# A change to a kernel

A Trainium2 kernel in raw Bass. Each change is traced through the code before it is run; then its result is given, and at the end why.

## The inputs

From the reference program:

~~~python
kernel_name = 'mk_gnn_ffn_d4_gnn_r16_f70b1a'
~~~

The reference program's inputs, by name, type and shape:

~~~text
x: float32 [3125, 256]
src: int32 [103125]
dst: int32 [103125]
edge_attr_64: float32 [103125, 64]
edge_type_8: int32 [103125]
edge_weight: float32 [103125]
node_type_4: int32 [3125]
L0_gnn_w: float32 [256, 256]
L0_gnn_b: float32 [256]
L0_ffn_sW1: float32 [256, 256]
L0_ffn_sb1: float32 [256]
L0_ffn_sW2: float32 [256, 128]
L0_ffn_sb2: float32 [128]
L0_ffn_sW3: float32 [128, 256]
L0_ffn_sb3: float32 [256]
L0_ffn_eW1: float32 [4, 256, 128]
L0_ffn_eb1: float32 [4, 128]
L0_ffn_eW2: float32 [4, 128, 64]
L0_ffn_eb2: float32 [4, 64]
L0_ffn_eW3: float32 [4, 64, 256]
L0_ffn_eb3: float32 [4, 256]
L0_ffn_gW: float32 [256, 4]
L0_ffn_gb: float32 [4]
L1_gnn_k_linears: float32 [4, 256, 256]
L1_gnn_q_linears: float32 [4, 256, 256]
L1_gnn_v_linears: float32 [4, 256, 256]
L1_gnn_a_linears: float32 [4, 256, 256]
L1_gnn_relation_att: float32 [8, 4, 64, 64]
L1_gnn_relation_msg: float32 [8, 4, 64, 64]
L1_gnn_relation_pri: float32 [8, 4]
L1_gnn_skip: float32 [4]
L1_ffn_gamma: float32 [256]
L1_ffn_beta: float32 [256]
L1_ffn_Wr: float32 [256, 8]
L1_ffn_br: float32 [8]
L1_ffn_W1: float32 [8, 256, 512]
L1_ffn_b1: float32 [8, 512]
L1_ffn_W2: float32 [8, 512, 256]
L1_ffn_b2: float32 [8, 256]
L2_gnn_Wq: float32 [256, 256]
L2_gnn_Wk: float32 [256, 256]
L2_gnn_Wv: float32 [256, 256]
L2_gnn_W1: float32 [64, 256]
L2_gnn_b1: float32 [256]
L2_gnn_W2: float32 [256, 8]
L2_gnn_b2: float32 [8]
L2_gnn_Wo: float32 [256, 256]
L2_gnn_bo: float32 [256]
L2_ffn_Wr: float32 [256, 8]
L2_ffn_br: float32 [8]
L2_ffn_ln_g: float32 [8, 256]
L2_ffn_ln_b: float32 [8, 256]
L2_ffn_W1: float32 [8, 256, 1024]
L2_ffn_b1: float32 [8, 1024]
L2_ffn_W2: float32 [8, 1024, 256]
L2_ffn_b2: float32 [8, 256]
L3_gnn_W: float32 [256, 256]
L3_gnn_a_src: float32 [256]
L3_gnn_a_dst: float32 [256]
L3_gnn_bias: float32 [256]
L3_ffn_Wr: float32 [256, 8]
L3_ffn_br: float32 [8]
L3_ffn_W1: float32 [8, 256, 256]
L3_ffn_b1: float32 [8, 256]
L3_ffn_g1: float32 [8, 256]
L3_ffn_be1: float32 [8, 256]
L3_ffn_m1: float32 [8, 256]
L3_ffn_v1: float32 [8, 256]
L3_ffn_W2: float32 [8, 256, 256]
L3_ffn_b2: float32 [8, 256]
L3_ffn_g2: float32 [8, 256]
L3_ffn_be2: float32 [8, 256]
L3_ffn_m2: float32 [8, 256]
L3_ffn_v2: float32 [8, 256]
L3_ffn_Wo: float32 [8, 256, 256]
L3_ffn_bo: float32 [8, 256]
~~~

## The kernel

This version passes the check below. Parts that the changes do not touch are left out, as marked.

~~~python
from contextlib import ExitStack
import numpy as np
import concourse.bass as bass
from concourse import mybir
F32 = mybir.dt.float32
BF16 = mybir.dt.bfloat16
I32 = mybir.dt.int32
ACT = mybir.ActivationFunctionType
ALU = mybir.AluOpType
AX = mybir.AxisListType
P = 128
NODES, EDGES, D = 3125, 103125, 256
# ... lines 13 to 16 left out
CHUNKS = -(-EDGES // P)
EPAD = CHUNKS * P
# ... lines 19 to 40 left out
EDGE_ROWS = -(-CHUNKS // P)
# ... lines 42 to 62 left out
    def sb(self, name, shape, dt=F32):
        return self.stack.enter_context(self.nc.sbuf_tensor(self._name(name), shape, dt))
    def ps(self, name, shape, dt=F32):
        return self.stack.enter_context(self.nc.psum_tensor(self._name(name), shape, dt))
    def sem(self, name):
        s = self.nc.alloc_semaphore(self._name(name))
        self.sems.append(s)
        return s
class Chain:
    def __init__(self, eng, sem):
        self.eng, self.sem, self.n, self.base = eng, sem, 0, 0
# ... lines 74 to 77 left out
def setup(k):
    nc = k.nc
    k.x = nc.alloc_sbuf_tensor("x_res", [P, TILES, D], F32)
    k.ident = nc.alloc_sbuf_tensor("ident", [P, P], F32)
# ... lines 82 to 97 left out
        k.weight = lanes.sb("edge_w", [P, CHUNKS])
# ... lines 99 to 101 left out
def edge_records(k, records):
    nc, a = k.nc, k.a
    R = EDGE_ROWS
    spans = [(r, r * P, min(P, CHUNKS - r * P)) for r in range(R)]
    with k.phase() as ph:
# ... lines 107 to 110 left out
        turned = [ph.ps(f"turned{r}", [P, 512]) for r in range(R)]
        type_in, loaded, made, typed = (ph.sem(n) for n in ("type_in", "loaded", "made", "typed"))
        full, filled, stored, padded = (ph.sem(n) for n in ("full", "filled", "stored", "padded"))
        with nc.Block() as block:
            @block.sync
            def _(sp):
                sp.dma_start(etype[:, :], a["etype_lanes"]).then_inc(type_in, 16)
                for n, row in enumerate((a["src_row"], a["dst_rows"].rearrange("p i -> (p i)").rearrange("(o e) -> o e", o=1))):
                    for r, c, m in spans:
                        sp.dma_start(ends[0:m, r, n, :], row[:, c * P:(c + m) * P].rearrange("o (c e) -> (o c) e", e=P)
                                     ).then_inc(loaded, 16)
                sp.wait_ge(padded, 2)
                sp.dma_start(records[0:1, :], outer[0:1, :]).then_inc(stored, 16)
                sp.dma_start(records[1 + EPAD:1 + EPAD + P, :], outer[:, :]).then_inc(stored, 16)
# ... lines 125 to 128 left out
                sp.wait_ge(stored, 16 * (2 + R))
            @block.gpsimd
            def _(pool):
                pool.memset(outer[:, :], 0).then_inc(padded, 1)
                pool.wait_ge(padded, 1)
                pool.memset(outer[:, 1:2], NO_NODE).then_inc(padded, 1)
                pool.memset(fields[:, :, :, :], 0).then_inc(made, 1)
            @block.vector
            def _(dve):
                dve.wait_ge(type_in, 16)
                dve.tensor_copy(etype_f[:, :], etype[:, :]).then_inc(typed, 1)
                dve.wait_ge(loaded, 32 * R)
                dve.wait_ge(made, 1)
# ... lines 142 to 148 left out
            def _(pe):
                pe.wait_ge(typed, 1)
                for r, c, m in spans:
                    pe.transpose(turned[r][0:m, 0:P], etype_f[:, c:c + m], k.ident[:, :]).then_inc(full, 1)
def align_edges(k):
    nc, a = k.nc, k.a
    Q, T = SLOT_ROWS, TILES
# ... lines 156 to 161 left out
    with k.phase() as ph:
# ... lines 163 to 180 left out
        turned = [ph.ps(f"turned{q}", [P, 512]) for q in range(4)]
        consts, counted, summed, chained = (ph.sem(n) for n in ("consts", "counted", "summed", "chained"))
        placed, gathered, unpacked = ph.sem("placed"), ph.sem("gathered"), ph.sem("unpacked")
        tabled, loaded, rowed = (ph.sem(n) for n in ("tabled", "loaded", "rowed"))
        full, copied = ph.sem("full"), ph.sem("copied")
        with nc.Block() as block:
            @block.gpsimd
            def _(pool):
                pool.memset(ones[:, :], 1.0).then_inc(consts, 1)
                pool.memset(ones_c[:, :], 1.0).then_inc(consts, 1)
                pool.iota(chunk[:, :], [[1, Q]], base=0, channel_multiplier=Q,
                          allow_small_or_imprecise_dtypes=True).then_inc(consts, 1)
                pool.wait_ge(placed, 1)
                for q in range(Q):
                    pool.indirect_dma_start(
                        out=records[:, q, :, :].rearrange("p e f -> p (e f)"), out_offset=None, in_=edge_record,
                        in_offset=bass.IndirectOffsetOnAxis(ap=start_i[:, q:q + 1], axis=0)).then_inc(gathered, 16)
            @block.vector
            def _(dve):
# ... lines 200 to 254 left out
                for n in range(2):
                    for q in range(Q):
                        m = n * Q + q
                        dve.wait_ge(full, m + 1)
                        dve.tensor_copy(indices[:, n, q::Q], turned[m % 4][:, 0:SLOTS // Q]).then_inc(copied, 1)
                dve.wait_ge(copied, 2 * Q)
                dve.tensor_copy(k.slot_index[:, :], indices[:, 1, :])
                B = SLOT_BATCH
# ... lines 263 to 276 left out
            def _(pe):
                pe.wait_ge(counted, 1)
                pe.matmul(total[:, 0:T], ones[:, :], below[:, :], start=True, stop=True).then_inc(summed, 1)
                pe.wait_ge(unpacked, 1)
                for n, rows in enumerate((src, typed)):
                    for q in range(Q):
                        m = n * Q + q
                        if m >= 4:
                            pe.wait_ge(copied, m - 3)
                        pe.transpose(turned[m % 4][:, 0:P], rows[:, q, :], k.ident[:, :]).then_inc(full, 1)
            @block.sync
            def _(sp):
# ... lines 289 to 292 left out
                sp.dma_start(k.slot_tile[0:1, :], tile_dram[:, 0:SLOTS // RUN]).then_inc(loaded, 16)
# ... lines 294 to 306 left out
                sp.wait_ge(loaded, 16)
# ... lines 308 to 314 left out
WINDOWS = -(-(CHUNKS + NODE_GROUPS) // WINDOW_UNITS)
UNITS = WINDOWS * WINDOW_UNITS
# ... lines 317 to 320 left out
BLOCK_SLOTS = (BLOCK_WINDOWS - 1) * WINDOW_UNITS + WINDOW_SLOTS
GROUP_SLOTS = UNITS + BLOCK_SLOTS - CHUNKS + WINDOW_SLOTS
def edge_units(k, ph, lane_b, key_b, unit_w, places, evicts, bases):
    nc, a = k.nc, k.a
    R, N = EDGE_ROWS, UNITS
    Q = 4
    W = -(-N // Q)
    spans = [(r, r * P, min(P, CHUNKS + 1 - r * P)) for r in range(R)]
    parts = [(q, q * W, min(W, N - q * W)) for q in range(Q)]
# ... lines 330 to 336 stand in the diff
        ints, lane, key = inner.sb("ints", [P, R, P], I32), inner.sb("lane", [P, R, P]), inner.sb("key", [P, R, P])
        limit, limit_i = inner.sb("limit", [P, 2, R]), inner.sb("limit_i", [P, 2, R], I32)
        shift = inner.sb("chunk_shift", [P, R])
        chosen = inner.sb("chosen", [P, R, N])
        group, slot = inner.sb("group", [1, 1 + N]), inner.sb("slot", [1, WINDOWS, WINDOW_UNITS])
        base, block = inner.sb("base", [1, padded]), inner.sb("block_base", [1, 1 + BLOCKS])
        offset, carry = inner.sb("offset", [1, BLOCKS, BLOCK_WINDOWS]), inner.sb("carry", [1, BLOCKS, BLOCK_WINDOWS])
        sizes = ((0, NODES_EACH), (1, SLOT_COLS))
        lane_ps = [inner.ps(f"lane{q}", [P, 512]) for q in range(Q)]
        key_ps = [inner.ps(f"key{q}", [P, 512]) for q in range(Q)]
# ... lines 347 to 352 stand in the diff
                rows = (a["src_row"], a["dst_rows"].rearrange("p i -> (p i)").rearrange("(o e) -> o e", o=1))
                sp.wait_ge(made, 3)
                for n, row in enumerate(rows):
                    for r, c, m in spans:
# ... lines 357 to 366 stand in the diff
                        "o (c e) -> (o c) e", e=P)).then_inc(loaded, 16)
            @body.gpsimd
            def _(pool):
                pool.memset(ends[:, R - 1, :, :], NO_NODE).then_inc(made, 1)
                pool.memset(ends[:, 0, 2, :], 0).then_inc(made, 1)
                pool.memset(weight[:, R - 1, :], 0.0).then_inc(made, 1)
                pool.iota(chunk[:, :], [[P, R]], base=0, channel_multiplier=1,
                          allow_small_or_imprecise_dtypes=True).then_inc(made, 1)
                pool.iota(numbers[:, :], [[1, N]], base=0, channel_multiplier=0,
                          allow_small_or_imprecise_dtypes=True).then_inc(made, 1)
            @body.vector
# ... lines 378 to 384 stand in the diff
                step(dve.tensor_copy(dstf[:, :, :], ends[:, :, 1, :]))
                step(dve.tensor_copy(limit[:, 1, :], dstf[:, :, P - 1]))
                step(dve.tensor_scalar(limit[:, :, :], limit[:, :, :], float(NODES - 1), None, ALU.min))
                step(dve.tensor_scalar(limit[:, :, :], limit[:, :, :], float(FIFTH), None, ALU.mult))
                step(dve.tensor_copy(limit_i[:, :, :], limit[:, :, :]))
                step(dve.tensor_scalar(limit_i[:, :, :], limit_i[:, :, :], FIFTH_BITS, None, ALU.logical_shift_right))
                step(dve.tensor_copy(limit[:, :, :], limit_i[:, :, :]))
                step(dve.tensor_tensor(limit[:, :, :], limit[:, :, :], chunk[:, :].unsqueeze(1).to_broadcast([P, 2, R]), ALU.add))
                step(dve.tensor_scalar(limit[:, 1, :], limit[:, 1, :], 1.0, None, ALU.add))
                step(dve.tensor_scalar(shift[:, :], chunk[:, :], float(CHUNKS), 2.0 * N, ALU.is_ge, ALU.mult))
# ... lines 395 to 399 left out
                step(dve.tensor_tensor(key[:, :, :], key[:, :, :], shift[:, :].unsqueeze(2).to_broadcast([P, R, P]), ALU.add))
                dve.sem_inc(valued, 1)
                for r, c, m in spans:
# ... lines 403 to 408 left out
                for q, at, n in parts:
                    dve.scalar_tensor_tensor(key_b[:, at:at + n], numbers[:, at:at + n], -float(PAIR_ROWS),
                                             key_ps[q][:, 0:n], ALU.mult, ALU.add).then_inc(keyed, 1)
# ... lines 412 to 432 left out
                    every = (slice(0, 1),) + (slice(None),) * (len(rows.shape) - 1)
                    step(dve.tensor_scalar(rows[every], rows[every], 0.0, None, ALU.max))
                by_window = "o b j -> o (b j)"
                for n, size in sizes:
                    dve.tensor_scalar(evicts[0:1, :, n, :], offset[0:1, :, :], float(size), None, ALU.mult)
                    dve.tensor_scalar(bases[0:1, :, n], block[0:1, 1:], float((NODES_EACH, 1)[n]), None, ALU.mult)
                    step(dve.tensor_scalar(places[0:1, :, WINDOW_UNITS + n], carry[0:1, :, :].rearrange(by_window)[:, 0:WINDOWS],
                                           float(size), None, ALU.mult))
                dve.wait_ge(weighed, 1)
# ... lines 442 to 449 stand in the diff
                    for values, out in ((lane, lane_ps), (key, key_ps)):
                        for q, at, n in parts:
                            ins = pe.matmul(out[q][:, 0:n], values[0:m, r, :], chosen[0:m, r, at:at + n],
                                            start=r == 0, stop=r == R - 1)
                ins.then_inc(summed, 1)
                for q, at, n in parts:
                    pe.wait_ge(taken, q + 1)
                    for r, c, m in spans:
                        ins = pe.matmul(lane_ps[q][0:1, 0:n], chunk[0:m, r:r + 1], chosen[0:m, r, at:at + n],
                                        start=r == 0, stop=r == R - 1)
                ins.then_inc(counted, 1)
                for q, at, n in parts:
                    pe.wait_ge(keyed, q + 1)
                    for r, c, m in spans:
                        ins = pe.matmul(key_ps[q][:, 0:n], weight[0:m, r, :], chosen[0:m, r, at:at + n],
                                        start=r == 0, stop=r == R - 1)
                ins.then_inc(weighed, 1)
def edge_matrices(k):
    nc = k.nc
    U, C, E, W = WINDOW_UNITS, PAIR_ROWS, NODES_EACH, WINDOW_SLOTS
    k.counts = nc.dram_tensor("edge_counts", [P, TILES, GROUP_SLOTS * E], F32, kind="Internal").ap()
    k.pair_weights = nc.dram_tensor("pair_weights", [C, GROUP_SLOTS, P], F32, kind="Internal").ap()
    with k.phase() as ph:
# ... lines 473 to 485 left out
        made, lanes_hot, keys_hot, lanes_wide, keys_weighed = (
            ph.sem(n) for n in ("made", "lanes_hot", "keys_hot", "lanes_wide", "keys_weighed"))
# ... lines 488 to 490 left out
        with nc.Block() as block:
            @block.gpsimd
            def _(pool):
                pool.memset(none[:, :], 0.0).then_inc(made, 1)
                pool.memset(count_stage[:, :, :, :], 0.0).then_inc(made, 1)
                for w in range(WINDOWS):
                    shape = [P, U, C]
                    pool.wait_ge(keys_hot, w + 1)
                    pool.tensor_tensor(key_w[:, w % 2, :, :], hot_key[:, w % 2, :, :],
                                       unit_w[:, w * U:(w + 1) * U].unsqueeze(2).to_broadcast(shape), ALU.mult
                                       ).then_inc(keys_weighed, 1)
            @block.vector
            def _(dve):
                dve.tensor_copy(iota_b[:, :], k.lane_iota[:, :]).then_inc(made, 1)
                dve.memset(weight_stage[:, :, :], 0.0).then_inc(made, 1)
                for window in (count_ps, weight_ps):
                    dve.memset(window[:, :, :], 0.0).then_inc(made, 1)
                dve.wait_ge(made, 6)
# ... lines 509 to 517 left out
            def _(pe):
# ... lines 519 to 527 left out
                pe.wait_ge(made, 6)
# ... lines 529 to 558 left out
            def _(act):
                regs = [[act.alloc_register(ph._name(f"evict{n}_{j}")) for j in range(BLOCK_WINDOWS)] for n in range(2)]
                def widen(w):
                    act.wait_ge(lanes_hot, w + 1)
                    act.activation(lane_f[:, w % 2, :, :], hot_lane[:, w % 2, :, :], ACT.Copy).then_inc(lanes_wide, 1)
                act.wait_ge(made, 6)
                widen(0)
                for w in range(WINDOWS):
# ... lines 567 to 578 left out
                    act.activation(out, counted.rearrange("p g (e s) -> p s g e", s=TILES), ACT.Copy).then_inc(count_kept, 1)
# ... lines 580 to 585 left out
                    act.activation(weight_stage[0:C, b % 2, bass.ds(at, W * P)],
                                   weight_ps[0:C, :, :].rearrange("p b c -> p (b c)"), ACT.Copy).then_inc(weight_kept, 1)
# ... lines 588 to 619 left out
class EdgeMLP:
    def __init__(self, k, ph):
# ... lines 622 to 634 left out
        self.padded = ph.sem("edge_padded")
    def load_weights(self, sp):
# ... lines 637 to 640 left out
        sp.wait_ge(self.padded, 2)
# ... lines 642 to 644 left out
    def pad_weights(self, pool):
        pool.memset(self.w2[:, :, :], 0.0).then_inc(self.padded, 1)
        pool.memset(self.b2[:, :], 0.0).then_inc(self.padded, 1)
# ... lines 648 to 683 left out
def edge_tables(k):
    nc, a = k.nc, k.a
    with k.phase() as ph:
        loaded, made, chained = ph.sem("loaded"), ph.sem("made"), ph.sem("chained")
# ... lines 688 to 702 left out
        with nc.Block() as block:
            @block.sync
            def _(sp):
                sp.dma_start(k.dst[:, :], a["dst_lanes"]).then_inc(loaded, 16)
                sp.dma_start(k.weight[:, :], a["weight_lanes"]).then_inc(loaded, 16)
                sp.dma_start(k.src[:, :], a["src_lanes"]).then_inc(loaded, 16)
                sp.dma_start(k.x[:, :, :], a["x_lanes"]).then_inc(x_in, 16)
                sp.wait_ge(x_in, 16)
            @block.gpsimd
            def _(pool):
                pool.memset(k.ident[:, :], 0.0).then_inc(made, 1)
                pool.iota(k.lane_iota[:, :], [[1, P]], base=0, channel_multiplier=0,
                          allow_small_or_imprecise_dtypes=True).then_inc(made, 1)
                pool.iota(k.lane_col[:, :], [[0, 1]], base=0, channel_multiplier=1,
                          allow_small_or_imprecise_dtypes=True).then_inc(made, 1)
                pool.wait_ge(made, 3)
                pool.affine_select(out=k.ident[:, :], in_=k.ident[:, :], compare_op=ALU.not_equal, fill=1.0,
                                   base=0, pattern=[[-1, P]], channel_multiplier=1).then_inc(made, 1)
                pool.memset(zeros[:, :], 0.0).then_inc(zeroed, 1)
                pool.wait_ge(zeroed, 1)
                pool.dma_start(k.edge_bias[:, EPAD:EPAD + P], zeros[:, :]).then_inc(tail_cleared, 16)
                pool.wait_ge(tail_cleared, 16)
            @block.vector
            def _(dve):
                step = Chain(dve, chained)
                dve.wait_ge(loaded, 48)
                dve.wait_ge(made, 3)
# ... lines 730 to 759 left out
                dve.wait_ge(made, 4)
                dve.tensor_copy(deg[:, :], deg[:, :]).then_inc(made, 1)
                dve.wait_ge(made, 6)
                step(dve.tensor_tensor(k.dinv[:, :], k.dinv[:, :], has[:, :], ALU.mult))
            @block.scalar
            def _(act):
                act.wait_ge(made, 5)
                act.activation(k.dinv[:, :], deg[:, :], ACT.Sqrt).then_inc(made, 1)
# ... lines 768 to 786 left out
def node_tiles(k, ph, src, width, load, rhs, evacuate, store=None, stores=0, xT=None, links=0,
# ... lines 788 to 793 left out
    turned = [ph.ps(f"turned{i}", [P, 512]) for i in range(8 - 3 * banks)]
# ... lines 795 to 801 left out
    with nc.Block() as block:
        @block.sync
        def _(sp):
            weights_count.append(load(sp, weights_in))
            if store:
                with sp.Fori(0, bodies) as i:
                    for u in range(UNROLL):
                        t = i * UNROLL + u
                        sp.wait_ge(product_out, t + 2)
                        store(sp, t, stage[:, u, :], stored[u])
                for u in range(UNROLL):
                    sp.wait_ge(stored[u], 16 * stores * bodies)
# ... lines 814 to 829 left out
            def _(pool):
                with pool.Fori(0, bodies) as i:
                    for u in range(UNROLL):
                        t = i * UNROLL + u
                        pool.wait_ge(ringT_full, t + 1)
                        pool.tensor_copy(xT[:, :, bass.ds(t * P, P)], ringT[:, u, :, :]).then_inc(kept, 1)
        @block.tensor
        def _(pe):
            pe.wait_ge(weights_in, weights_count[0])
            with pe.Fori(0, bodies) as i:
                for u in range(UNROLL):
                    t = i * UNROLL + u
                    pe.wait_ge(ring_full, t + 1)
                    pe.wait_ge(ringT_full, i * UNROLL + max(0, u - len(turned) + 1))
# ... lines 844 to 872 left out
def normal_tiles(k, ph, src, xn, width, load, rhs, evacuate, store=None, stores=0, xT=None, links=0,
# ... lines 874 to 876 left out
    N = 1 if again is None else 2
# ... lines 878 to 883 left out
    turned = [ph.ps(f"turned{i}", [P, 512]) for i in range(8 - 3 * banks)]
# ... lines 885 to 899 left out
    with nc.Block() as block:
        @block.sync
        def _(sp):
            weights_count.append(load(sp, weights_in))
            if affine:
                for n in range(2):
                    sp.dma_start(gb[:, n, :], affine[n].to_broadcast([P, D])).then_inc(affine_in, 16)
            if store:
                for t in range(TILES):
                    sp.wait_ge(product_out, t + 1)
                    store(sp, t, stage[:, t % U, :], stored[t % U])
                for u in range(U):
                    sp.wait_ge(stored[u], 16 * stores * G)
# ... lines 913 to 961 left out
            def _(pool):
                pool.wait_ge(affine_in, 32)
                for g in range(G):
                    pool.wait_ge(normal[1], (g + 1) * U)
                    pool.tensor_tensor(xn[:, span(g), :], xn[:, span(g), :],
                                       gb[:, 0, :].unsqueeze(1).to_broadcast([P, U, D]), ALU.mult).then_inc(gained, 1)
        @block.tensor
        def _(pe):
            pe.wait_ge(weights_in, weights_count[0])
            for g in range(G):
                for t in tiles_of(g):
# ... lines 973 to 976 left out
                    if t >= len(turned):
                        pe.wait_ge(ringT_full, t - len(turned) + 1)
# ... lines 979 to 1058 left out
    RING, S, E = 6, STEP_NODES, NODES_EACH
# ... lines 1060 to 1102 left out
            def _(pool):
                mlp.pad_weights(pool)
            @block.scalar
            def _(act):
                act.sem_inc(mlp.h_out, HIDDEN_BANKS)
                act.sem_inc(mlp.r_out, 1)
                act.wait_ge(mlp.w_in, 16 * (4 + JOBS))
                for b in range(BATCHES):
                    for col in range(2):
                        for kk in range(KK):
                            mlp.activate(act, b, col, kk)
                    mlp.keep(act, b, b % 2)
# ... lines 1115 to 1177 left out
def gate_weights(k, logits, gates, experts, kind, bias=None, chosen=None):
# ... lines 1179 to 1182 left out
    with k.phase() as ph:
# ... lines 1184 to 1188 left out
        loaded, consts, chained, exps, exp_in = (ph.sem(n) for n in ("loaded", "consts", "chained", "exps", "exp_in"))
        n_exp = {"softmax": 1, "top2": 1, "top2_of_softmax": 2, "top2_renormalized": 1}[kind]
        with nc.Block() as block:
            @block.sync
            def _(sp):
                sp.dma_start(br[:, :], bias.to_broadcast([P, E])).then_inc(loaded, 16)
            @block.gpsimd
            def _(pool):
                pool.memset(low[:, :, :], 1.0).then_inc(consts, 1)
                pool.wait_ge(consts, 1)
                pool.affine_select(out=low[:, :, :], in_=low[:, :, :], compare_op=ALU.is_gt, fill=0.0,
                                   base=0, pattern=[[1, E], [-1, E]], channel_multiplier=0).then_inc(consts, 1)
            @block.scalar
            def _(act):
                for n in range(n_exp):
                    act.wait_ge(exp_in, n + 1)
                    act.activation(work[:, :, :], work[:, :, :], ACT.Exp).then_inc(exps, 1)
            @block.vector
            def _(dve):
# ... lines 1208 to 1218 left out
                dve.wait_ge(loaded, 16)
# ... lines 1220 to 1306 left out
            def _(sp):
                if E > 2:
                    with sp.Fori(1, E // 2) as pair:
                        for s in range(2):
                            e = pair * 2 + s
                            sp.wait_ge(out_full, e * TILES)
                            ahead.load(sp, e, s)
# ... lines 1314 to 1444 left out
            def _(sp):
                sp.dma_start(d.nodes.rearrange("(t p) d -> p t d", p=P), xn[:, :, :]).then_inc(nodes_stored, 16)
                sp.dma_start(d.out_bias[:, :, :], out_bias.rearrange("o (e d) -> o e d", e=E).to_broadcast([P, E, D])
                             ).then_inc(d.second_part_in, 16)
                for e in range(E):
                    sp.dma_start(d.second_part[:, e, :], second_part[e, :, :]).then_inc(d.second_part_in, 16)
                sp.wait_ge(nodes_stored, 16)
# ... lines 1452 to 1543 left out
def expert_blocks(k, d, first_part):
    nc = k.nc
    E, C, H, NB = d.experts, d.chunks, d.hidden, d.blocks
    UNITS = 4
    AHEAD = C + UNITS - 1
    with k.phase() as ph:
# ... lines 1550 to 1554 left out
        t_ps = ph.ps("turned", [P, KK, BLOCK])
# ... lines 1556 to 1560 left out
        turned, xT_full, loading = ph.sem("turned"), ph.sem("xT_full"), ph.sem("loading")
# ... lines 1562 to 1571 left out
        with nc.Block() as block:
            @block.sync
            def _(sp):
                reg = sp.alloc_register(ph._name("expert"))
                def load(s, u, turn, left):
                    sp.wait_ge(unit_out, s * C + (UNITS - 1))
                    sp.sem_inc(loading, 1)
                    e = expert_of(sp, reg, s)
                    sp.dma_start(w1[:, u, :], first_part[bass.ds(e, 1), :, :].rearrange("o p c -> (o p) c")
                                 ).then_inc(w1_in[u], 16)
                blocks(sp, load)
            @block.gpsimd
            def _(pool):
                def gather(s):
                    if s > 1:
                        pool.wait_ge(turned, s - 1)
# ... lines 1588 to 1645 left out
            def _(act):
                act.sem_inc(unit_out, AHEAD)
                def hidden(s, u, turn, left):
                    act.wait_ge(out_full, s * 2 + 2)
                    for c in range(C):
                        act.wait_ge(unit_full, s * C + (c + 1))
                        act.activation(hid[:, u, c, :], units[c % UNITS][:, 0:BLOCK], ACT.Gelu,
                                       bias=w1[:, u, d.bias_at + c:d.bias_at + c + 1]).then_inc(unit_out, 1)
                blocks(act, hidden)
# ... lines 1655 to 1695 left out
            def _(sp):
                load(sp, 0)
            @block.scalar
            def _(act):
                load(act, 1)
            @block.vector
            def _(dve):
                for g in range(GROUPS):
                    dve.wait_ge(got_in[g], 16 * 2)
                    for n in range(2):
                        if n == 1:
                            dve.wait_ge(added, (2 * g + 1) * UNROLL)
                        for t in range(g * UNROLL, (g + 1) * UNROLL):
                            xt = k.x[:, t, :]
                            dve.scalar_tensor_tensor(xt, got[:, n, t, :], d.gates[:, n, t:t + 1], xt, ALU.mult, ALU.add
                                                     ).then_inc(added, 1)
# ... lines 1712 to 1726 left out
def load_small(k, pairs):
    with k.phase() as ph:
        loaded = ph.sem("loaded")
        with k.nc.Block() as block:
            @block.sync
            def _(sp):
                for dst, src in pairs:
                    sp.dma_start(dst, src).then_inc(loaded, 16)
                sp.wait_ge(loaded, 16 * len(pairs))
def attention_pass(k, table, qs, heads, sums, bias=None):
    nc = k.nc
    H, B, HD, NB, U = heads, SLOT_BATCH, D // heads, SLOT_BATCHES, SLOT_UNIT
    W, R, E = H * (HD + 1), B * H, U * P
# ... lines 1740 to 1744 left out
    with k.phase() as ph:
# ... lines 1746 to 1761 left out
        bank = ph.ps("small", [P, 512])
# ... lines 1763 to 1795 left out
        with nc.Block() as block:
# ... lines 1797 to 1925 left out
            def _(pe):
# ... lines 1927 to 1981 left out
                def turn_ends(t):
# ... lines 1983 to 1985 left out
                    pe.transpose(ends_ps[:, R:2 * R], top[:, 0:1], k.ident[0:R, 0:R]).then_inc(ends_full, 1)
# ... lines 1987 to 2060 left out
            def _(dve):
# ... lines 2062 to 2076 left out
                dve.tensor_scalar(minus_ident[:, :], k.ident[:, :], -1.0, None, ALU.mult).then_inc(cleared, 1)
# ... lines 2078 to 2091 left out
                def reduce(t, n, made=GROUPS // 2):
                    b = number(t)
                    dve.wait_ge(q_out, b * GROUPS + (n * (GROUPS // 2) + made + QUERY_BANKS))
# ... lines 2095 to 2219 left out
def normalized_sums(k, sums, heads, out):
    HD = D // heads
# ... lines 2222 to 2225 left out
            def _(dve):
                step = Chain(dve, chained)
                step(dve.tensor_scalar(share[:, :, :], sums[:, :, :, HD], 0.5, None, ALU.max))
                step(dve.reciprocal(share[:, :, :], share[:, :, :]))
                for t in range(TILES):
                    ins = dve.tensor_tensor(out[:, t, :].rearrange("p (h d) -> p h d", h=heads), sums[:, t, :, 0:HD],
                                            share[:, t, :].unsqueeze(2).to_broadcast([P, heads, HD]), ALU.mult)
                step(ins)
class TypedWeights:
    def __init__(self, k, ph):
# ... lines 2236 to 2238 left out
        self.loaded, self.zeroed, self.blocked = ph.sem("typed_loaded"), ph.sem("blocks_zeroed"), ph.sem("blocks_in")
    def clear(self, pool):
        pool.memset(self.blocks[:, :, :, :, :], 0.0).then_inc(self.zeroed, 1)
    def begin(self, sp, a):
        HD = D // L1_HEADS
        sp.dma_start(self.weights[:, :, :, :, :], a["L1_gnn_w"]).then_inc(self.loaded, 16)
        sp.dma_start(self.pri[:, :, :], a["L1_gnn_pri"]).then_inc(self.loaded, 16)
# ... lines 2246 to 2259 left out
def order_types(k, ph, order, ahead, gains, eps=1e-5):
# ... lines 2261 to 2281 left out
        ph.sem(n) for n in ("measured", "spreads", "rooted", "inverse", "scaled", "normal"))
    hot_full, inverse_full, nodes_stored = ph.sem("hot_full"), ph.sem("inverse_full"), ph.sem("nodes_stored")
    HD = D // L1_HEADS
    with nc.Block() as block:
        @block.sync
        def _(sp):
            sp.dma_start(types[:, :], a["type_lanes"]).then_inc(typed, 16)
            sp.dma_start(skip[:, :], a["L1_gnn_skip"].to_broadcast([P, E])).then_inc(skipped, 16)
            ahead.begin(sp, a)
            for g in range(G):
                sp.wait_ge(normal, (g + 1) * U)
                sp.dma_start(order.nodes[g * GROUP:(g + 1) * GROUP, :].rearrange("(t p) d -> p t d", p=P),
                             xn[:, g * U:(g + 1) * U, :]).then_inc(nodes_stored, 16)
            sp.wait_ge(nodes_stored, 16 * G)
# ... lines 2296 to 2335 left out
        def _(dve):
# ... lines 2337 to 2412 left out
            dve.wait_ge(ahead.loaded, 32)
# ... lines 2414 to 2419 left out
def typed_tables(k, ahead, order, qs, table):
    nc = k.nc
    HD = D // L1_HEADS
# ... lines 2423 to 2427 left out
    with k.phase() as ph:
# ... lines 2429 to 2436 left out
        t_ps, q_ps = ph.ps("turned", [P, 2, KK, P]), ph.ps("q", [P, 2, D])
# ... lines 2438 to 2440 left out
        turned, xT_full, q_full, q_out = (ph.sem(n) for n in ("turned", "xT_full", "q_full", "q_out"))
        kv_full, kv_out, r_full = (ph.sem(n) for n in ("kv_full", "kv_out", "r_full"))
        outs, stored = [ph.sem(f"related_out{n}") for n in range(2)], [ph.sem(f"stored{n}") for n in range(2)]
        loaded = [ph.sem(f"queries_in{n}") for n in range(2)]
# ... lines 2445 to 2449 left out
        with nc.Block() as block:
            @block.gpsimd
            def _(pool):
                def gather(p):
                    if p >= RING:
                        pool.wait_ge(turned, p - RING + 1)
# ... lines 2456 to 2484 left out
            def _(sp):
                for n in range(KEPT):
                    sp.wait_ge(kept[n], 32 * len(range(n, COUPLES, KEPT)))
                for g in range(G):
                    if g >= 2:
                        sp.wait_ge(less, 2 * g - 3)
                    sp.dma_start(loads[g % 2], order.queries[g * GROUP:(g + 1) * GROUP, :].rearrange("(t p) d -> p t d", p=P)
                                 ).then_inc(loaded[g % 2], 16)
            @block.scalar
            def _(act):
                def keep_turned(p):
                    act.wait_ge(turned, p + 1)
                    act.activation(xT[:, 2 * p:2 * p + 2, :, :], t_ps[:, :, :, :], ACT.Copy).then_inc(xT_full, 1)
                def keep_kv(u):
                    act.wait_ge(kv_full, u + 1)
                    act.activation(kvT[:, u % 2, :, :, :], kv_ps[u % 2][:, :, :, :], ACT.Copy).then_inc(kv_out, 1)
                def cast(g, m):
                    if m == 0:
                        act.wait_ge(loaded[g % 2], 16 * (g // 2 + 1))
# ... lines 2504 to 2507 left out
                    act.activation(parts(g)[m], value, ACT.Copy).then_inc(part, 1)
# ... lines 2509 to 2511 left out
                for s in range(NU):
# ... lines 2513 to 2516 left out
                    for j in range(0, J, 2):
# ... lines 2518 to 2521 left out
                        act.activation(stage[:, s % 2, :, n, o * P + g * HD:o * P + (g + 1) * HD], r_ps[j % 4][:, :, :],
                                       ACT.Copy).then_inc(outs[0], 1)
# ... lines 2524 to 2531 left out
            def _(dve):
# ... lines 2533 to 2550 left out
                dve.wait_ge(ahead.loaded, 32)
# ... lines 2552 to 2570 left out
            def _(pe):
# ... lines 2572 to 2575 left out
                def turn(p):
# ... lines 2577 to 2582 left out
                    ins.then_inc(turned, 1)
# ... lines 2584 to 2615 left out
                pe.wait_ge(ahead.loaded, 32)
# ... lines 2617 to 2627 left out
def layer1_gnn(k):
    nc, a = k.nc, k.a
    H, HD = L1_HEADS, D // L1_HEADS
# ... lines 2631 to 2658 left out
def layer2_gnn(k):
    nc, a = k.nc, k.a
    H = 8
    HD = D // H
# ... lines 2663 to 2705 left out
SPAN_TILES = 3
SPAN = SPAN_TILES * P
def gat_dense(k, ha, scores):
    nc, a = k.nc, k.a
    spans = [(0, 1)] + [(t, min(SPAN_TILES, TILES - t)) for t in range(1, TILES, SPAN_TILES)]
    RING, OUT_BANKS, AHEAD, STORES = 3, 6, 20, 3
    src_scores, dst_scores = scores[:, 0, :], scores[:, 1, :]
    with k.phase() as ph:
# ... lines 2714 to 2724 left out
        turned_ps, row_ps = ph.ps("turned", [P, 512]), ph.ps("row", [P, 512])
        made, loaded, counts_in = ph.sem("made"), ph.sem("loaded"), [ph.sem(f"counts_in{n}") for n in range(STORES)]
        measured, gauged, widened, limited, chained = (
            ph.sem(n) for n in ("measured", "gauged", "widened", "limited", "chained"))
        maxed, joined, turned, lowered, row_full, row_out = (
            ph.sem(n) for n in ("maxed", "joined", "turned", "lowered", "row_full", "row_out"))
# ... lines 2731 to 2738 left out
        with nc.Block() as block:
            @block.sync
            def _(sp):
                for g, (t, n) in enumerate(spans):
                    if g >= STORES:
                        sp.wait_ge(weighted, number(g - STORES + 1, 0))
                    sp.dma_start(counts[:, g % STORES, :, 0:n * P], k.counts[:, :, t * P:(t + n) * P]).then_inc(counts_in[g % STORES], 16)
                    if g == 0:
                        sp.dma_start(bias[:, :], a["L3_gnn_bias"].to_broadcast([P, D])).then_inc(loaded, 16)
                sp.wait_ge(loaded, 16)
            @block.gpsimd
            def _(pool):
                pool.memset(ones[:, :], 1.0).then_inc(made, 1)
            @block.scalar
            def _(act):
                act.wait_ge(ready, 1)
                for g, (t, n) in enumerate(spans):
                    for r, source in enumerate((row_ps, turned_ps)):
                        act.wait_ge(row_full, 2 * g + r + 1)
                        act.activation(rows[:, g % 2, r, 0:n * P], source[:, 0:n * P], ACT.Copy).then_inc(row_out, 1)
# ... lines 2759 to 2764 left out
            def _(pe):
                def turn(g):
# ... lines 2767 to 2772 left out
                    ins.then_inc(turned, 1)
# ... lines 2774 to 2789 left out
                pe.wait_ge(made, 1)
                pe.wait_ge(measured, 1)
                pe.transpose(row_ps[0:2, 0:P], outer[:, :], k.ident[:, :]).then_inc(gauged, 1)
# ... lines 2793 to 2805 left out
            def _(dve):
# ... lines 2807 to 2829 left out
                def lower(g):
                    t, n = spans[g]
                    dve.wait_ge(turned, g + 1)
# ... lines 2833 to 2895 left out
                dve.wait_ge(loaded, 16)
# ... lines 2897 to 2917 left out
def layer3_gnn(k):
    nc, a = k.nc, k.a
    with k.phase() as ph:
        scores, ha = ph.sb("scores", [P, 2, TILES]), ph.sb("h_one", [P, TILES, D + 1])
        with k.phase() as middle:
# ... lines 2923 to 2925 left out
            with k.phase() as inner:
                ps, folded, copied = inner.ps("folded", [P, 512]), inner.sem("folded"), inner.sem("copied")
                filled = inner.sem("filled")
                with nc.Block() as block:
                    @block.gpsimd
                    def _(pool):
                        pool.memset(ha[:, :, D:D + 1], 1.0).then_inc(filled, 1)
                        pool.wait_ge(filled, 1)
                    @block.tensor
                    def _(pe):
                        for kk in range(KK):
                            for o in range(KK):
                                ins = pe.matmul(ps[:, 2 * kk:2 * kk + 2], wo[:, o, kk * P:(kk + 1) * P], att[:, o, :],
                                                start=o == 0, stop=o == KK - 1)
                        ins.then_inc(folded, 1)
                    @block.vector
                    def _(dve):
                        dve.wait_ge(folded, 1)
                        for kk in range(KK):
                            ins = dve.tensor_copy(wt[:, kk, D:D + 2], ps[:, 2 * kk:2 * kk + 2])
                        ins.then_inc(copied, 1)
                        dve.wait_ge(copied, 1)
# ... lines 2948 to 2969 left out
            def _(sp):
                sp.dma_start(bs[:, :, :], a["L0_ffn_sb"]).then_inc(biases_in, 16)
                sp.dma_start(be[:, :, :], a["L0_ffn_eb"]).then_inc(biases_in, 16)
                shared.begin(sp)
                experts.begin(sp)
# ... lines 2975 to 2996 left out
def layer3_ffn(k):
    nc, a = k.nc, k.a
    E, C = 8, len(EXPERTS3.chunks)
    with k.phase() as ph:
# ... lines 3001 to 3006 left out
            def _(sp):
                for t, n in ((b, "b"), (g, "g"), (be, "be"), (m, "m"), (v, "v")):
                    sp.dma_start(t[:, :, :], a[f"L3_ffn_{n}"]).then_inc(norms_in, 16)
                experts.begin(sp)
        with k.phase() as inner:
            xn = inner.sb("xn", [P, TILES, D])
            routed(k, xn, xT, a["L3_ffn_Wr"], E, logits)
        gate_weights(k, logits, gates, E, "softmax", a["L3_ffn_br"])
        with k.phase() as inner:
            chained, rooted = inner.sem("chained"), inner.sem("rooted")
            with nc.Block() as block:
                @block.vector
                def _(dve):
                    step = Chain(dve, chained)
                    dve.wait_ge(norms_in, 80)
                    dve.tensor_scalar(v[:, :, :], v[:, :, :], 1e-3, None, ALU.add).then_inc(rooted, 1)
                    dve.wait_ge(rooted, 2)
                    step(dve.reciprocal(v[:, :, :], v[:, :, :]))
                    step(dve.tensor_tensor(g[:, :, :], g[:, :, :], v[:, :, :], ALU.mult))
                    step(dve.tensor_tensor(b[:, :, :], b[:, :, :], m[:, :, :], ALU.subtract))
                    step(dve.tensor_tensor(b[:, :, :], b[:, :, :], g[:, :, :], ALU.mult))
                    step(dve.tensor_tensor(b[:, :, :], b[:, :, :], be[:, :, :], ALU.add))
                @block.scalar
                def _(act):
                    act.wait_ge(rooted, 1)
                    act.activation(v[:, :, :], v[:, :, :], ACT.Sqrt).then_inc(rooted, 1)
# ... lines 3033 to 3047 left out
            def _(sp):
                full = NODES // P
                sp.dma_start(out[0:full * P, :].rearrange("(t p) d -> p t d", p=P), k.x[:, 0:full, :]
                             ).then_inc(stored, 16)
                sp.dma_start(out[full * P:NODES, :], k.x[0:NODES - full * P, full, :]).then_inc(stored, 16)
                sp.wait_ge(stored, 32)
def lay_out(i):
    o = {}
    def padded(a, rows, fill=0):
        a = np.asarray(a)
        return np.concatenate([a, np.full((rows - a.shape[0],) + a.shape[1:], fill, a.dtype)])
    def lanes(a, fill=0):
        return np.ascontiguousarray(padded(a, EPAD, fill).reshape(CHUNKS, P).T)
    def halves(w):
        w = np.asarray(w)
        s = w.shape
        w = w.reshape(s[:-2] + (s[-2] // P, P, s[-1]))
        return np.ascontiguousarray(np.swapaxes(w, -3, -2))
    def row(b):
        return np.ascontiguousarray(np.asarray(b).reshape(1, -1))
    o["x_lanes"] = np.ascontiguousarray(padded(i["x"], NPAD).reshape(TILES, P, D).transpose(1, 0, 2))
    o["src_row"] = row(padded(i["src"], EPAD))
# ... lines 3070 to 3076 stand in the diff
        cols = []
        for w in matrices:
            w = np.asarray(w)
            w = w.reshape((-1,) + w.shape[-2:])
            rows = -(-w.shape[1] // P) * P
            w = np.concatenate([w, np.zeros((w.shape[0], rows - w.shape[1], w.shape[2]), w.dtype)], axis=1)
            cols.append(halves(w).reshape(w.shape[0], P, -1))
        return np.ascontiguousarray(np.concatenate(cols, axis=2))
    def columns(*vectors):
# ... lines 3086 to 3099 left out
    o["type_lanes"] = np.ascontiguousarray(padded(i["node_type_4"], NPAD).reshape(TILES, P).T)
# ... lines 3101 to 3106 left out
    o["L1_gnn_skip"] = row(i["L1_gnn_skip"])
    o["dst_rows"] = np.ascontiguousarray(padded(i["dst"], EPAD, NO_NODE).reshape(P, CHUNKS))
    o["attr"] = np.ascontiguousarray(padded(i["edge_attr_64"], EPAD).T)
# ... lines 3110 to 3114 left out
    o["L2_gnn_Wo"], o["L2_gnn_bo"] = halves(i["L2_gnn_Wo"]), row(i["L2_gnn_bo"])
    o["L3_gnn_W"], o["L3_gnn_WT"] = halves(i["L3_gnn_W"]), halves(np.asarray(i["L3_gnn_W"]).T)
    o["L3_gnn_att"] = halves(np.stack([np.asarray(i["L3_gnn_a_src"]), np.asarray(i["L3_gnn_a_dst"])], axis=1))
    o["L3_gnn_bias"] = row(i["L3_gnn_bias"])
    o["L0_ffn_gW"], o["L0_ffn_gb"] = halves(i["L0_ffn_gW"]), row(i["L0_ffn_gb"])
    o["L0_ffn_sW"] = packed(i["L0_ffn_sW1"], i["L0_ffn_sW2"], i["L0_ffn_sW3"])
    o["L0_ffn_eW"] = packed(i["L0_ffn_eW1"], i["L0_ffn_eW2"], i["L0_ffn_eW3"])
    o["L0_ffn_sb"], o["L0_ffn_sb3"] = columns(i["L0_ffn_sb1"], i["L0_ffn_sb2"]), row(i["L0_ffn_sb3"])
    o["L0_ffn_eb"], o["L0_ffn_eb3"] = columns(i["L0_ffn_eb1"], i["L0_ffn_eb2"]), row(i["L0_ffn_eb3"])
    o["L1_ffn_gamma"], o["L1_ffn_beta"] = row(i["L1_ffn_gamma"]), row(i["L1_ffn_beta"])
    o["L1_ffn_Wr"], o["L1_ffn_br"] = halves(i["L1_ffn_Wr"]), row(i["L1_ffn_br"])
# ... lines 3126 to 3132 left out
    o["L1_ffn_second"], o["L1_ffn_b2"] = packed(i["L1_ffn_W2"]), row(i["L1_ffn_b2"])
    o["L2_ffn_Wr"], o["L2_ffn_br"] = halves(i["L2_ffn_Wr"]), row(i["L2_ffn_br"])
    o["L2_ffn_first"] = first_parts(i["L2_ffn_W1"], i["L2_ffn_b1"], i["L2_ffn_ln_g"], i["L2_ffn_ln_b"])
    o["L2_ffn_second"], o["L2_ffn_b2"] = packed(i["L2_ffn_W2"]), row(i["L2_ffn_b2"])
# ... lines 3137 to 3153 left out
~~~

## The check

Each version is built for the chip and then run in the instruction-level simulator with its race detector on. The run must end, and the outputs must be finite and agree with the reference within bounds. A version can fail by a data race, a semaphore race, a deadlock, NaN or inf, wrong values, a read of memory that it has not written, or a refusal by the build. The simulator fills memory that was never written with NaN and refuses most reads of bytes that still belong to an earlier tile.

## Change 1, to the kernel above

~~~diff
--- before.py
+++ after.py
@@ -330,7 +330,7 @@
     padded = BLOCKS * BLOCK_WINDOWS
     with k.phase() as inner:
         ends = inner.sb("ends", [P, R, 3, P], I32)
-        weight = inner.sb("weight", [P, R, P])
+        weight, by_lane = inner.sb("weight", [P, R, P]), inner.sb("weight_by_lane", [P, CHUNKS])
         chunk = inner.sb("chunk", [P, R])
         numbers = inner.sb("unit_numbers", [P, N])
         srcf, dstf, tilef = (inner.sb(n, [P, R, P]) for n in ("srcf", "dstf", "tilef"))
@@ -347,6 +347,7 @@
         loaded, made, chained = inner.sem("loaded"), inner.sem("made"), inner.sem("chained")
         valued, picked, summed, taken, counted = (inner.sem(n) for n in ("valued", "picked", "summed", "taken", "counted"))
         keyed, weighed = inner.sem("keyed"), inner.sem("weighed")
+        weight_in, turned, weight_rows = inner.sem("weight_in"), inner.sem("turned"), inner.sem("weight_rows")
         with nc.Block() as body:
             @body.sync
             def _(sp):
@@ -357,10 +358,7 @@
                         real = min(m, CHUNKS - c)
                         sp.dma_start(ends[0:real, r, n, :], row[:, c * P:(c + real) * P].rearrange("o (c e) -> (o c) e", e=P)
                                      ).then_inc(loaded, 16)
-                for r, c, m in spans:
-                    real = min(m, CHUNKS - c)
-                    sp.dma_start(weight[0:real, r, :], a["weight_row"][:, c * P:(c + real) * P].rearrange("o (c e) -> (o c) e", e=P)
-                                 ).then_inc(loaded, 16)
+                sp.dma_start(by_lane[:, :], a["weight_lanes"]).then_inc(weight_in, 16)
                 for r, c, m in spans:
                     first = 0 if r else 1
                     sp.dma_start(ends[first:m, r, 2, :], rows[1][:, (c + first - 1) * P:(c + m - 1) * P].rearrange(
@@ -378,7 +376,7 @@
             def _(dve):
                 step = Chain(dve, chained)
                 dve.wait_ge(made, 5)
-                dve.wait_ge(loaded, 16 * 4 * R)
+                dve.wait_ge(loaded, 16 * 3 * R)
                 dve.tensor_copy(limit[:, 0, :], ends[:, :, 2, P - 1])
                 dve.tensor_copy(srcf[:, :, :], ends[:, :, 0, :])
                 dve.tensor_scalar(ints[:, :, :], ends[:, :, 0, :], 7, None, ALU.logical_shift_right)
@@ -442,8 +440,22 @@
                 for q, at, n in parts:
                     ins = dve.tensor_copy(unit_w[:, at:at + n], key_ps[q][:, 0:n])
                 step(ins)
+            @body.scalar
+            def _(act):
+                act.wait_ge(made, 5)
+                for r, c, m in spans:
+                    real = min(m, CHUNKS - c)
+                    act.wait_ge(turned, r + 1)
+                    act.activation(weight[0:real, r, :], key_ps[r // 4][0:real, r % 4 * P:(r % 4 + 1) * P], ACT.Copy
+                                   ).then_inc(weight_rows, 1)
             @body.tensor
             def _(pe):
+                pe.wait_ge(weight_in, 16)
+                for r, c, m in spans:
+                    real = min(m, CHUNKS - c)
+                    pe.transpose(key_ps[r // 4][0:real, r % 4 * P:(r % 4 + 1) * P], by_lane[:, c:c + real], k.ident[:, :]
+                                 ).then_inc(turned, 1)
+                pe.wait_ge(weight_rows, R)
                 pe.wait_ge(valued, 1)
                 for r, c, m in spans:
                     pe.wait_ge(picked, r + 1)
@@ -3070,7 +3082,6 @@
     o["src_lanes"] = lanes(i["src"])
     o["dst_lanes"] = lanes(i["dst"], NO_NODE)
     o["weight_lanes"] = lanes(i["edge_weight"])
-    o["weight_row"] = row(padded(i["edge_weight"], EPAD))
     o["L0_gnn_w"] = halves(i["L0_gnn_w"])
     o["L0_gnn_b"] = row(i["L0_gnn_b"])
     def packed(*matrices):
~~~

### Trace

1. Hunks in order.
 - Hunk 1 adds SBUF tile `by_lane` [P, CHUNKS] F32 to the inner phase.
 - Hunk 2 adds semaphores `weight_in`, `turned`, `weight_rows`.
 - Hunk 3 replaces R DMAs of `weight_row` into `weight` (on `loaded`) with one DMA of `weight_lanes` into `by_lane` (on `weight_in`).
 - Hunk 4 lowers the vector wait from `16 * 4 * R` to `16 * 3 * R`.
 - Hunk 5 adds a scalar block copying `key_ps[r // 4]` columns into `weight`, and a PE prologue transposing `by_lane` into those columns, followed by `pe.wait_ge(weight_rows, R)`.
 - Hunk 6 drops `o["weight_row"]`.

2. Sizes. `CHUNKS` = ceil(103125/128) = 806 and `R` = `EDGE_ROWS` = ceil(806/128) = 7. In `spans`, m is 128 for r = 0..5; for r = 6, c = 768 and m = min(128, 807 - 768) = 39. `real` is 128 for r = 0..5 and min(39, 38) = 38 for r = 6. `by_lane` costs 806 * 4 = 3224 bytes per partition. The full SBUF total cannot be formed from the printed lines.

3. Do the `loaded` counts still agree? The first loop issues 2 * 7 = 14 DMAs and the `ends[first:m, r, 2, :]` loop issues 7, so 21 DMAs give 336. `16 * 3 * R` is 336, the full total. The wait can be met only when all have landed, so no partial sum of DMA increments can satisfy it early. The removed DMAs were the only printed increments that disappear.

4. Does the vector engine still get `weight` ordered? `weight` is read by PE in the last loop, `weight[0:m, r, :]`. Its writers are now the pool memset of row R-1 and the scalar copies. Scalar waits `made` 5, which needs all five pool increments, so the memset has finished before the copy into `weight[0:38, 6, :]`. Partition 38 of r = 6 stays zero from the memset, and m = 39 reads it. PE waits `weight_rows` 7, and only scalar increments that semaphore. These bytes are written and ordered.

5. Are the values right? `lanes` reshapes to (CHUNKS, P) and transposes, so `by_lane[e, c]` is the weight of edge c*128 + e. Transposing `by_lane[:, c:c + real]` gives [real, 128] with row c and column e, which is what the removed `o (c e) -> (o c) e` view loaded. Padding is zero in both. The operand form matches `etype_f[:, c:c + m]` with `k.ident` in `edge_records`: stationary data with 128 partitions, an identity of [128, 128], fp32 output. Values agree.

6. Is the new input ready? `sp.dma_start(by_lane[:, :], a["weight_lanes"]).then_inc(weight_in, 16)` is the sole increment of `weight_in`, and PE waits 16 before its first transpose. `weight_lanes` remains in `lay_out` and is already used by `edge_tables`. Whether a left-out line still names `weight_row` cannot be seen. `k.ident` is written in `edge_tables`; the call order is in left-out lines.

7. Deadlock? PE waits `weight_in`, issued by sync after `made` 3, which depends on pool alone. Scalar waits `made` 5 and then `turned` 1..7, each supplied by a PE transpose that needs nothing from scalar. PE then waits `weight_rows` 7. `valued` is incremented by vector, and the printed waits before it depend on `made` and `loaded`. No cycle appears.

8. Banks of the new transposes. Each `key_ps[q]` is [P, 512] F32, which is 2048 bytes per partition, exactly one bank.
 - r = 0 writes `key_ps[0]` columns 0:128.
 - r = 1 writes `key_ps[0]` columns 128:256.
 - r = 3 writes `key_ps[0]` columns 384:512.
 - r = 4 moves to `key_ps[1]` columns 0:128.
 - r = 6 writes `key_ps[1]` partitions 0:38, columns 256:384.
 The columns never overlap, so no byte is overwritten. A transpose that clears has-written bits over the bank leaves the data of earlier columns intact, and nothing accumulates here. By bytes alone the scheme holds.

9. Who touches a bank at the same time? The PE loop has no wait between transposes: `pe.transpose(...).then_inc(turned, 1)` runs r = 0, 1, 2, 3 back to back. Scalar has `act.wait_ge(turned, r + 1)`, so with `turned` = 1 it may read `key_ps[0][0:128, 0:128]`. At that moment PE is free to write `key_ps[0][0:128, 128:256]` for r = 1. Both cover partitions 0..127 of one bank.
 The Trainium skill's PSUM page says that a TensorE write and a ScalarE read in the same bank and 32-partition quadrant at once collide, even on disjoint columns; the hardware does not stall, and the reader mostly gets wrong data.

10. Could another line order them? Scalar's first read could be delayed by `made` 5, but that wait makes the copy later, not ordered against r = 1, 2 or 3. PE's only wait on scalar is `pe.wait_ge(weight_rows, R)`, placed after all seven transposes. So the scalar copy of r = 0 is unordered with the PE writes of r = 1..3, the copy of r = 1 with r = 2..3, and in `key_ps[1]` the copy of r = 4 with the writes of r = 5 and 6.

11. Is overlap likely in time as well? `by_lane` arrives after 14 earlier DMAs were issued on sync, while the five pool instructions need no DMA. Scalar is therefore probably already parked on `turned` 1 when the first transpose finishes, and the second transpose is next in PE's queue. Scalar starts while r = 1 is in flight. The contrast inside this kernel is plain: `edge_records` gives each r its own bank, and the later `key_ps[q]` matmuls wait `keyed, q + 1` for the bank they rewrite.

12. Remaining places. The later matmuls into `key_ps[0]` and `key_ps[1]` follow `weight_rows` 7, so scalar's reads are finished by then. `key_ps[2]` and `key_ps[3]` are untouched by the prologue. The scalar read from PSUM into fp32 SBUF is legal for that engine.

13. Weighing. Counts, values, shapes and the wait graph hold up. The fault is the unordered PE write and scalar read in one PSUM bank and the same quadrants, from r = 0 against r = 1 onward; no printed line orders them, and the timing makes them coincide. Space and a stray use of `weight_row` remain unseen and rank below. The forecast is a data race reported as a PSUM bank conflict on `key_ps[0]`.

Verdict before the run: it fails with a data race (chance of passing: 10 in 100).

### Result

The version failed with a data race.

~~~text
PsumBankConflict: PSUM bank conflict (core 0): Activation READ(key0_132) and the earlier PE WRITE(key0_132) both use PSUM bank 4, partitions 0-31, and nothing orders them: the earlier instruction is PE instruction #834 and engine Activation is only synchronized with PE instructions through #831.
Prior Instruction I-883 :  PE Matmult out=[dt.float32@key0_132_set+384:[[512, 128], [1, 128]]] in=[dt.float32@ident_set:[[128, 128], [1, 128]], dt.float32@weight_by_lane_109_set+384:[[806, 128], [1, 128]]] start_tensor_calc=True stop_tensor_calc=True is_transpose=True tile_size=(128, 128) tile_position=(0, 0)  update:S[turned_147]++1
Current Instruction I-864 : ACT Activation wait:S[turned_147]>=1 out=[dt.float32@weight_108_set:[[896, 128], [1, 128]]] in=[dt.float32@key0_132_set:[[512, 128], [1, 128]], 0, 1, 0] func=ActivationFunctionType.Copy  update:S[weight_rows_148]++1
~~~

## Trying a fix

Steps 9 and 10 found it. The read waits only for `turned` 1, thus PE #831; the conflicting write at key0_132+384, from weight column 384, is r = 3, PE #834. The copy can be made to follow every transpose into its bank: `turned` four for `key_ps[0]`, `turned` R for `key_ps[1]`.

~~~diff
--- before.py
+++ after.py
@@ -446,5 +446,5 @@
                 for r, c, m in spans:
                     real = min(m, CHUNKS - c)
-                    act.wait_ge(turned, r + 1)
+                    act.wait_ge(turned, min(R, (r // 4 + 1) * 4))
                     act.activation(weight[0:real, r, :], key_ps[r // 4][0:real, r % 4 * P:(r % 4 + 1) * P], ACT.Copy
                                    ).then_inc(weight_rows, 1)
~~~

The copies of r = 0 to 3 now wait for `turned` 4 and those of r = 4 to 6 for 7, so PE has left each bank before scalar reads it. PE's seven transposes need nothing from scalar, so the longer waits can be met, and `weight_rows` 7 still guards the later matmuls. No space or semaphore is added. The remaining risk is a second fault that the bank conflict hid, likely only in lines left out. Chance of passing: 90 in 100.

The patched version passed the check.

The pass confirms, in the simulator, that waiting for a bank's last transpose orders the copies; the patched version was not run on a chip. The patch cures the fault. Each copy must be ordered against each transpose into its bank, in one direction or the other. The patch puts the transposes first; letting PE wait for each copy before its next transpose into that bank would also be in order. It gives up only the overlap of copies with transposes in the same bank: transposes into `key_ps[1]` may still overlap copies out of `key_ps[0]`. No second fault showed, and the printed lines show no other place to mend.

## Why change 1 failed

The rule comes from the Trainium skill's PSUM page: a conflict goes by bank and 32-partition quadrant, not by address. Before the change the weights came by DMA straight into SBUF, so no transpose and no scalar read used `key_ps`.

A run on a chip could go wrong: the page says the collision is not arbitrated, raises `PSUM_COLLISION`, and mostly gives the reader wrong data. The extent for this kernel is not run.

The trace in hindsight. The forecast was right, and by the real cause. Step 9 decided it, by setting `act.wait_ge(turned, r + 1)` against transposes that share one bank; step 10 confirmed that `pe.wait_ge(weight_rows, R)` comes too late to order them, and both hold. Step 11's arrival timing is an estimate, which the reported lack of order does not need. Steps 2 and 6 left open the space total, a stray use of `weight_row` and the readiness of `k.ident`; the pass of the patched version settles these for the simulator. The trace named no second fault.

To carry over. When several PE transposes are packed into one PSUM bank and another engine drains them, check that each drain is ordered against every write to the same bank and 32-partition quadrant, not just against the write of its own columns. Either the write ends before the drain starts, or it waits for the drain.
